# A change to a kernel

A Trainium2 kernel in raw Bass. Each change is traced through the code before it is run; then its result is given, and at the end why.

## The inputs

The reference program's inputs, by name, type and shape:

~~~text
x: float32 [1, 256, 512]
ctx_1024: float32 [1, 25088, 512]
L0_xattn_Wq: float32 [128, 512]
L0_xattn_bq: float32 [128]
L0_xattn_Wk: float32 [128, 512]
L0_xattn_bk: float32 [128]
L0_xattn_Wv: float32 [512, 512]
L0_xattn_bv: float32 [512]
L0_attn_W_kv_down: float32 [512, 128]
L0_attn_W_k_up: float32 [128, 512]
L0_attn_W_v_up: float32 [128, 512]
L0_attn_W_q: float32 [512, 512]
L0_attn_W_q_rope: float32 [512, 32]
L0_attn_W_k_rope: float32 [128, 32]
L0_attn_W_o: float32 [512, 512]
L0_ffn_gate_w: float32 [8, 512]
L0_ffn_wg: float32 [8, 512, 128]
L0_ffn_wu: float32 [8, 512, 128]
L0_ffn_wd: float32 [8, 128, 512]
~~~

## The kernel

This version passes the check below. Parts that the changes do not touch are left out, as marked.

~~~python
from contextlib import ExitStack
import concourse.bass as bass
from concourse import mybir
ALU = mybir.AluOpType
ACT = mybir.ActivationFunctionType
F32 = mybir.dt.float32
F32R = mybir.dt.float32r
BF16 = mybir.dt.bfloat16
U32 = mybir.dt.uint32
AX_X = mybir.AxisListType.X
P = 128
T = 256
D = 512
TILE = 2048
EPS = 1e-5
SC = 1.0 / float(P) ** 0.5
HALF = (slice(0, TILE // 2), slice(TILE // 2, TILE))
UNITS = [(0, list(range(8))), (1, list(range(4))), (0, list(range(8, 16)))] + \
    [(1, list(range(4 * k, 4 * k + 4))) for k in range(1, 4)]
NU = len(UNITS)
class Steps:
    def __init__(self, sem, names, inc=1):
        self.sem, self.names, self.inc, self.done = sem, list(names), inc, 0
        self.value = {n: inc * (i + 1) for i, n in enumerate(self.names)}
        assert len(self.value) == len(self.names)
    def of(self, name):
        return self.sem, self.value[name]
    def mark(self, name):
        assert self.names[self.done] == name, (self.names[self.done], name)
        self.done += 1
        return self.sem, self.inc
class Named:
    pass
def half(r):
    return slice(r * P, r * P + P)
def flat(t):
    return t.rearrange("p a b -> p (a b)")
def signals(nc, ctx, NB):
    def steps(name, names, inc=1):
        return Steps(ctx.enter_context(nc.semaphore("s_" + name)), names, inc)
# ... lines 41 to 86 left out
        steps(n, range(2)) for n in ("hqh", "hql", "ck", "ckv", "qr", "kr", "k", "v", "ve"))
# ... lines 88 to 95 left out
    s.wta = steps("wta", [(0, 0), (2, 0), (3, 0), (4, 0), (5, 0), (5, 1)])
    s.wtv = steps("wtv", [(0, 1), (1, 0), (1, 1), (2, 1), (3, 1), (4, 1)])
    s.pv = steps("pv", range(NU))
    s.rc = steps("rc", [("inv", 0), ("wide", 0), ("inv", 1), ("wide", 1)])
    s.rr, s.rrs, s.ah, s.ae, s.al, s.wo = (steps(n, range(2)) for n in ("rr", "rr_s", "ah", "ae", "al", "wo"))
    s.lneh, s.lnel, s.lg = (steps(n, range(2)) for n in ("lne_h", "lne_l", "lg"))
    s.gt = steps("gt", [(n, r) for r in range(2) for n in ("copy", "max", "index", "float", "hot")])
    rk = [(0, 0), (0, 1), (1, 0), (1, 1)]
    s.gu = steps("gu", [(r, k, j) for r, k in rk for j in range(2)])
    s.gm, s.g2, s.it, s.ti, s.ith, s.itl = (steps(n, rk) for n in ("gm", "g2", "it", "ti", "ith", "itl"))
    s.wdh, s.wdl = (steps(n, range(4)) for n in ("wdh", "wdl"))
    s.wd = steps("wd", [(0, 0), (0, 1), (1, 0), (1, 1, 0), (1, 1, 1)])
    s.x2 = steps("x2", ["x"])
    s.o = steps("o", range(3))
    return s
def program(nc, x, ctxn, ctxt, wkt, wqt, wvt, bqk, bv, kvd, kup, vup, wq, qrope, krope, wo, gate, wg, wu, wd,
            cossin, ident, mask, iota, out):
    NB = ctxn.shape[0] // D
    last = NB - 1
    with ExitStack() as ctx:
        s = signals(nc, ctx, NB)
        def sb(name, shape, dt=F32):
            return ctx.enter_context(nc.sbuf_tensor(name, shape, dt))
        def several(name, n, shape, dt=F32):
            with ExitStack() as group:
                return [group.enter_context(nc.sbuf_tensor(f"{name}{i}", shape, dt)) for i in range(n)]
        def once(name, shape, dt=F32):
            with nc.sbuf_tensor(name, shape, dt) as t:
                return t
        ps = [ctx.enter_context(nc.psum_tensor(f"ps{i}", [P, 1024], F32)) for i in range(4)]
        def bank(i):
            return ps[i // 2][:, 512 * (i % 2):512 * (i % 2) + 512]
        bqk_s = sb("bqk_s", [P, 2])
        id_s = sb("id_s", [P, P])
# ... lines 130 to 139 left out
        zcol = sb("zcol", [P, 2])
        wz = once("wz", [P, 512], BF16)
        zsum = sb("zsum", [P, T])
        one_s = sb("one_s", [P, 1])
        eps_s = sb("eps_s", [P, 1])
        w_s = several("w", 4, [P, 512])
        wvh = sb("wvh", [P, 4, D], F32R)
        aT, _ = several("aT", 2, [P, 4, T])
        aTl, aTh = several("aTs", 2, [P, 4, T], F32R)
        wvl = sb("wvl", [P, 4, D], F32R)
        bv_s = sb("bv_s", [P, D])
        kvd_s = sb("kvd_s", [P, 4, P])
        kup_s = sb("kup_s", [P, D])
        vup_s = sb("vup_s", [P, D])
        qr_s = sb("qr_s", [P, 4, P])
        kr_s = sb("kr_s", [P, P])
# ... lines 156 to 158 left out
        io_s = sb("io_s", [P, 8])
# ... lines 160 to 167 left out
        ixf = sb("ixf", [P, 2])
        oh = sb("oh", [P, 2, 8])
        stream = ExitStack()
        def sm(name, shape, dt=F32):
            return stream.enter_context(nc.sbuf_tensor(name, shape, dt))
# ... lines 173 to 205 left out
        def sa(name, shape, dt=F32):
            return att.enter_context(nc.sbuf_tensor(name, shape, dt))
# ... lines 208 to 212 left out
        rt = rtx.enter_context(nc.sbuf_tensor("rt", [32, 3, 2, T], F32))
        cs2 = rtx.enter_context(nc.sbuf_tensor("cs2", [64, 2, T], F32))
        rtx.close()
        wT = [sa(f"wT{i}", [P, 512]) for i in range(4)]
        att.close()
        gm = [sb(f"gm{i}", [P, 512]) for i in range(2)]
        g2 = [sb(f"g2{i}", [P, 512]) for i in range(2)]
        it = [sb(f"it{i}", [P, 512]) for i in range(2)]
        ith = [sb(f"ith{i}", [P, 512], F32R) for i in range(2)]
        itl = [sb(f"itl{i}", [P, 512], F32R) for i in range(2)]
        o_s = sb("o_s", [P, 2, D])
        wq0 = zf
        wst = flat(h_s[:])
        x1, y_s = x_s, h_s
        xr = x.rearrange("a (r p) d -> p (a r) d", p=P)
        outr = out.rearrange("a (r p) d -> p (a r) d", p=P)
        ctn = ctxn.rearrange("(b p j) d -> b p (j d)", p=P, j=4)
        late = [(kvd_s[:], kvd), (qr_s[:], qrope), (kr_s[:], krope), (kup_s[:], kup), (vup_s[:], vup),
                (gate_s[:], gate), (cs_s[:], cossin), (mk_s[:], mask), (io_s[:], iota), (bv_s[:], bv)]
        ups = [tuple(flat(t[:, 2 * k:2 * k + 2]) for t in (wvt, wvh, wvl)) for k in range(2)]
        ups += [tuple(flat(t[:, c]) for t in m) for m in ((wg, wgh, wgl), (wu, wuh, wul)) for c in range(4)]
        mv = st[:, 12:16].rearrange("p (r k) -> p r k", r=2)
        SB, TB = ((4, 6), (5, 7)), (0, 3)
        UB, IB = ((5, 7), (4, 0)), (3, 6)
        SIDES = ((2, slice(0, T)), (5, slice(T, D)))
        def stat(k, n=2):
            return st[:, k:k + n]
        def col(m, k, n=1):
            return st[:, 32 * (m % 2) + k:32 * (m % 2) + k + n]
        def raw_t(b):
            return raw1 if b == 1 else rawt
        def raw_n(b, k):
            return wst if (b, k) == (1, 1) else rawn[:, HALF[k]]
        def t_landed(b, k):
            return (s.dtb if b == 1 else s.dt)[k]
        def n_landed(b, k):
            return s.dn0 if k == 0 else s.dn1b if b == 1 else s.dn1
        def n_part(parts, spare, b, k):
            return spare[:, HALF[1]] if (b, k) == (last, 1) else parts[(2 * b + k) % 3][:]
        def up_turn(b):
            i = (b - 17) // 2
            return i if b >= 17 and b % 2 == 1 and i < len(ups) else None
        def chunks(bk):
            return bank(bk).rearrange("p (c n) -> p c n", c=4)
        def sbank(p, u):
            return bank(SB[p % 2][u])
        def weights_t(p, u):
            return (s.wta if (p, u) in s.wta.value else s.wtv).of((p, u))
# ... lines 261 to 263 left out
            def load_t(b, k):
                e.dma_start(raw_t(b)[:, HALF[k]], ctxt[b][:, HALF[k]]).then_inc(*t_landed(b, k).mark(b))
            def load_n(b, k):
                e.dma_start(raw_n(b, k), ctn[b][:, HALF[k]]).then_inc(*n_landed(b, k).mark(b))
            def t_split(b, k):
                e.wait_ge(*s.th.of((b, k)))
                e.wait_ge(*s.tl.of((b, k)))
            def n_split(b, k):
                e.wait_ge(*s.nh.of((b, k)))
                e.wait_ge(*s.nl.of((b, k)))
# ... lines 274 to 326 left out
        def _(e):
            e.memset(wz[:], 0.0).then_inc(*s.wz.mark("wz"))
            e.memset(zacc[:], 0.0).then_inc(*s.pz.mark("zacc"))
            e.memset(one_s[:], 1.0).then_inc(*s.pz.mark("one"))
        @block.scalar
        def _(e):
            def copy(dst, src, scale=1.0):
                return e.activation(dst, src, ACT.Copy, scale=scale)
            def table(fn, c=1):
                return e.activation(sq[0:1, c:c + 1], sq[0:1, 0:1], fn)
            def split_t(b, k):
                e.wait_ge(*t_landed(b, k).of(b))
                if b == 1:
                    e.wait_ge(*s.kw.of(k))
                    e.wait_ge(*s.tl.of((0, k)))
                copy(th[:, HALF[k]], raw_t(b)[:, HALF[k]]).then_inc(*s.th.mark((b, k)))
            def split_n(b, k):
                e.wait_ge(*n_landed(b, k).of(b))
                if k == 0 and b >= 2:
                    e.wait_ge(*s.av.of(b - 2))
                if k == 1 and 1 <= b < last:
                    e.wait_ge(*s.avh.of(b - 1))
                copy(n_part(nh, th, b, k), raw_n(b, k)).then_inc(*s.nh.mark((b, k)))
            def key_part(b):
                e.wait_ge(*s.kp.of(b))
                e.activation(kph[:], bank(b % 2), ACT.Identity, bias=bqk_s[:, 1:2]).then_inc(*s.kph.mark(b))
            def weights(b):
                for g in range(2):
                    e.wait_ge(*s.s.of((b, g)))
                    if b and g == 0:
                        e.wait_ge(*s.zl.of(b - 1))
                        e.wait_ge(*s.za.of(b - 1))
                    gs = slice(512 * g, 512 * g + 512)
                    e.activation(zf[:, gs], bank(2 + g), ACT.Sigmoid, scale=SC).then_inc(*s.zf.mark((b, g)))
                e.wait_ge(*s.zf.of((b, 1)))
                copy(zh[b % 2][:], zf[:]).then_inc(*s.zh.mark(b))
            def query_weights(k):
                if k == 0:
                    e.wait_ge(*s.dwq2.of("w"))
                e.wait_ge(*s.th.of((last, k)))
                e.wait_ge(*s.tl.of((last, k)))
                n = slice(2 * k, 2 * k + 2)
                copy(flat(wqh[:, n]), flat(wq_s[:, n]), -0.125).then_inc(*s.wqh.mark(k))
# ... lines 370 to 410 left out
            def sum_turned(step, r, c, bk):
                e.wait_ge(*s.yt.of(step))
                copy(yTh[:, c, half(r)], chunks(bk)[:, c]).then_inc(*s.yt_e.mark(step))
            def output_weights(k):
                n = slice(2 * k, 2 * k + 2)
                copy(flat(woh[:, n]), flat(wo_s[:, n])).then_inc(*s.woh.mark(k))
            def root(m):
                e.wait_ge(*s.ln.of(("aggr", m)))
                e.activation(col(m, 14), col(m, 9), ACT.Sqrt, bias=eps_s[:]).then_inc(*s.lnq.mark(m))
            def key_copies(r, bk, part):
                src = bank(bk).rearrange("p (t n) -> p t n", t=4)
                for i in part:
                    copy(ka[64 * (i % 2):64 * (i % 2) + 32, i // 2::2, half(r)],
                         src[32 * i:32 * i + 32]).then_inc(*s.ka.mark((r, i)))
            def value_copy(r, bk):
                e.wait_ge(*s.v.of(r))
                copy(v_s[:, r, :], bank(bk)).then_inc(*s.ve.mark(r))
            def latent(r, bk):
                e.wait_ge(*s.ck.of(r))
                copy(ckv[:, half(r)], bank(bk)[:, 0:P]).then_inc(*s.ckv.mark(r))
            def query_copies(t, bk):
                e.wait_ge(*s.q.of(t))
                for i in (0, 2):
                    copy(qa[64 * (i % 2):64 * (i % 2) + 32, 2 * t + i // 2, :],
                         bank(bk)[32 * i:32 * i + 32, 0:T]).then_inc(*s.qaa.mark((t, i)))
# ... lines 436 to 458 left out
            e.wait_ge(*s.lne_a.of(1))
            copy(hqh[:, :, half(1)], hT[:, :, half(1)]).then_inc(*s.hqh.mark(1))
            e.wait_ge(*s.k.of(0))
            key_copies(0, 4, range(1))
# ... lines 463 to 485 left out
            def weights_out(p, u):
                e.wait_ge(*s.tr.of((p, u)))
                if p >= 2:
                    e.wait_ge(*s.pv.of(p - 2))
                copy(wT[2 * (p % 2) + u][:], bank(TB[u])).then_inc(*s.wta.mark((p, u)))
# ... lines 491 to 511 left out
            def norm_high(r, bk):
                e.wait_ge(*s.lnt.of(2 + r))
                copy(hTh[:, :, half(r)], chunks(bk), 2.0).then_inc(*s.lneh.mark(r))
            def norm_full(r, bk):
                e.wait_ge(*s.lnel.of(r))
                copy(hT[:, :, half(r)], chunks(bk), 2.0).then_inc(*s.lne_a.mark(2 + r))
            def down_high(k):
                e.wait_ge(*s.dwd[k % 2].of(k))
                copy(flat(wdh[:, 2 * k:2 * k + 2]), wds[k % 2][:]).then_inc(*s.wdh.mark(k))
            def square(r, k):
                e.wait_ge(*s.gm.of((r, k)))
                if r:
                    e.wait_ge(*s.it.of((r - 1, k)))
                e.activation(g2[k][:], gm[k][:], ACT.Square).then_inc(*s.g2.mark((r, k)))
            def turned(r, k):
                e.wait_ge(*s.ti.of((r, k)))
                if r:
                    e.wait_ge(*s.wd.of((r - 1, k)))
                copy(ith[k][:], bank(IB[k])).then_inc(*s.ith.mark((r, k)))
            norm_high(0, 6)
            norm_full(0, 6)
            root(3)
            e.wait_ge(*s.wo.of(1))
            down_high(0)
            down_high(1)
            square(0, 0)
            norm_high(1, 2)
            norm_full(1, 2)
            square(0, 1)
            turned(0, 0)
            down_high(2)
            square(1, 0)
            turned(0, 1)
            down_high(3)
            turned(1, 0)
            square(1, 1)
            turned(1, 1)
        @block.vector
        def _(e):
            def split_t(b, k):
                n = HALF[k]
                e.wait_ge(*t_landed(b, k).of(b))
                e.wait_ge(*s.th.of((b, k)))
                if b == 1:
                    e.wait_ge(*(s.kl.of("kl") if k == 0 else s.kp.of(0)))
                e.tensor_tensor(tl[:, n], raw_t(b)[:, n], th[:, n], ALU.subtract).then_inc(*s.tl.mark((b, k)))
            def split_n(b, k):
                e.wait_ge(*n_landed(b, k).of(b))
                e.wait_ge(*s.nh.of((b, k)))
                if k == 0 and b >= 2:
                    e.wait_ge(*s.av.of(b - 2))
                if k == 1 and 1 <= b < last:
                    e.wait_ge(*s.avh.of(b - 1))
                if (b, k) == (last, 1):
                    e.wait_ge(*s.kp.of(last))
                e.tensor_tensor(n_part(nl, tl, b, k), raw_n(b, k), n_part(nh, th, b, k),
                                ALU.subtract).then_inc(*s.nl.mark((b, k)))
            def key_part(b):
                e.wait_ge(*s.kph.of(b))
                e.scalar_tensor_tensor(out=kpl[:], in0=bank(b % 2), scalar=bqk_s[:, 1:2], in1=kph[:],
                                       op0=ALU.add, op1=ALU.subtract).then_inc(*s.kpl.mark(b))
            def weights(b):
                e.wait_ge(*s.zh.of(b))
                e.tensor_tensor(zl[b % 2][:], zf[:], zh[b % 2][:], ALU.subtract).then_inc(*s.zl.mark(b))
            def weight_sum(b):
                e.wait_ge(*s.zf.of((b, 1)))
                e.wait_ge(*(s.za.of(b - 1) if b else s.pz.of("zacc")))
                e.tensor_tensor(zacc[:], zacc[:], zf[:], ALU.add).then_inc(*s.za.mark(b))
            def query_weights(k):
                n = slice(2 * k, 2 * k + 2)
                e.wait_ge(*s.wqh.of(k))
                e.scalar_tensor_tensor(out=flat(wql[:, n]), in0=flat(wq_s[:, n]), scalar=-0.125, in1=flat(wqh[:, n]),
                                       op0=ALU.mult, op1=ALU.subtract).then_inc(*s.wql.mark(k))
            e.memset(eps_s[:], EPS).then_inc(*s.eps.mark("eps"))
            e.memset(sq[:], 1.0).then_inc(*s.sq0.mark("sq"))
# ... lines 587 to 591 left out
            e.wait_ge(*s.ln.of(("aggr", "first", 1)))
            e.tensor_scalar(stat(16), mv[:, :, 1], EPS, None, ALU.add).then_inc(*s.ln.mark("eps"))
            e.wait_ge(*s.lnq.of("first"))
            e.reciprocal(stat(20), stat(18)).then_inc(*s.ln.mark("rec"))
            e.wait_ge(*s.ln.of("rec"))
            e.tensor_tensor(stat(22), stat(16), stat(20), ALU.mult).then_inc(*s.ln.mark("mul"))
            e.wait_ge(*s.ln.of("mul"))
            e.tensor_tensor(stat(24), stat(22), stat(18), ALU.add).then_inc(*s.ln.mark("add"))
            e.wait_ge(*s.ln.of("add"))
            e.reciprocal(stat(26), stat(24)).then_inc(*s.ln.mark("inv"))
            e.wait_ge(*s.ln.of("inv"))
            for r in range(2):
                e.tensor_scalar(h_s[:, r, :], x_s[:, r, :], mv[:, r, 0:1], stat(26 + r, 1),
                                ALU.subtract, ALU.mult).then_inc(*s.lnh.mark(("first", r)))
            e.wait_ge(*s.wkh.of("w"))
            e.tensor_tensor(wkl[:], wk_s[:], wkh[:], ALU.subtract).then_inc(*s.wkl.mark("w"))
            split_t(0, 0)
            e.wait_ge(*s.lnt.of(("first", 1)))
            e.tensor_scalar(hT[:, :, P:T], chunks(7), 2.0, None, ALU.mult).then_inc(*s.lne_v.mark("first"))
            split_t(0, 1)
            split_n(0, 0)
            e.wait_ge(*s.qph.of("q"))
            e.scalar_tensor_tensor(out=qpl[:], in0=bank(6)[:, 0:T], scalar=bqk_s[:, 0:1], in1=qph[:],
                                   op0=ALU.add, op1=ALU.subtract).then_inc(*s.qpl.mark("q"))
            key_part(0)
            split_t(1, 0)
# ... lines 618 to 651 left out
            def output_weights(k):
                n = slice(2 * k, 2 * k + 2)
                e.wait_ge(*s.woh.of(k))
                e.tensor_tensor(flat(wol[:, n]), flat(wo_s[:, n]), flat(woh[:, n]), ALU.subtract).then_inc(*s.wol.mark(k))
            def norm_stats(m, bk):
                r = m % 2
                e.tensor_tensor(x1[:, r, :], bank(bk), x1[:, r, :], ALU.add).then_inc(*s.x1.mark(m))
                e.wait_ge(*s.x1.of(m))
                e.bn_stats(col(m, 0, 6), x1[:, r, :]).then_inc(*s.ln.mark(("stats", m)))
                e.wait_ge(*s.ln.of(("stats", m)))
                e.bn_aggr(col(m, 8, 2), col(m, 0, 6)).then_inc(*s.ln.mark(("aggr", m)))
                e.wait_ge(*s.ln.of(("aggr", m)))
                e.tensor_scalar(col(m, 12), col(m, 9), EPS, None, ALU.add).then_inc(*s.ln.mark(("eps", m)))
# ... lines 665 to 676 left out
            def query_low(r):
                e.wait_ge(*s.hqh.of(r))
                e.tensor_tensor(hql[:, :, half(r)], hT[:, :, half(r)], hqh[:, :, half(r)],
                                ALU.subtract).then_inc(*s.hql.mark(r))
# ... lines 681 to 691 left out
            def spread(r, u):
                n = half(r)
                if u == 0:
                    e.wait_ge(*s.rt.of((r, 2)))
                d = qk[64 * u + 32:64 * u + 64, :, n].rearrange("p (w s) n -> p w s n", w=2)
                a = rt[:, 2, :, n].rearrange("p w (o n) -> p w o n", o=1).to_broadcast([32, 2, 8, P])
                e.tensor_copy(d, a).then_inc(*s.ro.mark((r, u)))
            def query_copies(t, bk):
                e.wait_ge(*s.q.of(t))
                for i in (1, 3):
                    e.tensor_copy(qa[64 * (i % 2):64 * (i % 2) + 32, 2 * t + i // 2, :],
                                  bank(bk)[32 * i:32 * i + 32, 0:T]).then_inc(*s.qav.mark((t, i)))
# ... lines 704 to 708 left out
            for r in range(2):
                e.scalar_tensor_tensor(out=x_s[:, r, :], in0=bv_s[:], scalar=zcol[:, r:r + 1], in1=x_s[:, r, :],
                                       op0=ALU.mult, op1=ALU.add).then_inc(*s.xb.mark(r))
            output_weights(0)
            e.wait_ge(*s.xp.of(0))
# ... lines 714 to 717 left out
            e.wait_ge(*s.lnt.of(0))
            e.tensor_scalar(hT[:, :, half(0)], chunks(0), 2.0, None, ALU.mult).then_inc(*s.lne_v.mark(0))
            output_weights(1)
            query_low(0)
# ... lines 722 to 724 left out
            e.wait_ge(*s.lnt.of((1, 1)))
            e.tensor_scalar(hT[:, 0:2, half(1)], chunks(0)[:, 0:2], 2.0, None, ALU.mult).then_inc(*s.lne_v.mark(1))
            rope(0, 2)
            query_low(1)
# ... lines 729 to 735 left out
            def maxima(p):
                c = 4 // (UNITS[p][0] + 1)
                for u in range(2):
                    e.wait_ge(*s.ss.of((p, u)))
                    e.tensor_reduce(sm_s[:, 2 * p + u, 4:4 + c], sbank(p, u).rearrange("p (c n) -> p c n", c=c),
                                    AX_X, ALU.min).then_inc(*s.mx.mark((p, u)))
            def weights_out(p, u):
                e.wait_ge(*s.tr.of((p, u)))
                if p in (2, 3):
                    e.wait_ge(*s.pv.of(p - 2))
                e.tensor_copy(wT[2 * (p % 2) + u][:], bank(TB[u])).then_inc(*s.wtv.mark((p, u)))
            def sums(qt):
                p = max(p for p in range(NU) if UNITS[p][0] == qt)
                e.wait_ge(*s.ex.of((p, 1, 3 if qt == 0 else 1)))
                e.reciprocal(einv[:, qt, :], esum[:, qt, :]).then_inc(*s.rc.mark(("inv", qt)))
                e.wait_ge(*s.rc.of(("inv", qt)))
                e.tensor_copy(eexp, einv[:, qt, :].rearrange("p (h o) -> p h o", o=1).to_broadcast([P, 16, 32])
                              ).then_inc(*s.rc.mark(("wide", qt)))
            src = [bank(1 + qt).rearrange("p (t n) -> p t n", t=4) for qt in range(2)]
            r4 = rr[:].rearrange("p (t n) -> p t n", t=4)
            def out_high(qt):
                e.wait_ge(*s.rrs.of(qt))
                e.wait_ge(*s.pv.of(2 if qt == 0 else 5))
                e.tensor_tensor(aTh[:, :, half(qt)], src[qt], r4, ALU.mult).then_inc(*s.ah.mark(qt))
            def out_low(qt):
                n = half(qt)
                e.tensor_tensor(aT[:, :, n], src[qt], r4, ALU.mult).then_inc(*s.ae.mark(qt))
                e.wait_ge(*s.ae.of(qt))
                e.tensor_tensor(aTl[:, :, n], aT[:, :, n], aTh[:, :, n], ALU.subtract).then_inc(*s.al.mark(qt))
            maxima(0)
            query_copies(2, 2)
            maxima(1)
            query_copies(3, 1)
            weights_out(0, 1)
            maxima(2)
            weights_out(1, 0)
            weights_out(1, 1)
            maxima(3)
            weights_out(2, 1)
# ... lines 775 to 787 left out
            def norm_low(r, bk):
                n = half(r)
                e.wait_ge(*s.lneh.of(r))
                e.scalar_tensor_tensor(out=hTl[:, :, n], in0=chunks(bk), scalar=2.0, in1=hTh[:, :, n],
                                       op0=ALU.mult, op1=ALU.subtract).then_inc(*s.lnel.mark(r))
            def down_low(k):
                n = slice(2 * k, 2 * k + 2)
                e.wait_ge(*s.wdh.of(k))
                e.tensor_tensor(flat(wdl[:, n]), wds[k % 2][:], flat(wdh[:, n]), ALU.subtract).then_inc(*s.wdl.mark(k))
            def route(r, bk):
                e.wait_ge(*s.lg.of(r))
                e.tensor_copy(lg[:, r, :], bank(bk)[:, 0:8]).then_inc(*s.gt.mark(("copy", r)))
                e.wait_ge(*s.gt.of(("copy", r)))
                e.max(mx[:, r, :], lg[:, r, :]).then_inc(*s.gt.mark(("max", r)))
                e.wait_ge(*s.gt.of(("max", r)))
                e.max_index(ix[:, r, :], mx[:, r, :], lg[:, r, :]).then_inc(*s.gt.mark(("index", r)))
                e.wait_ge(*s.gt.of(("index", r)))
                e.tensor_copy(ixf[:, r:r + 1], ix[:, r, 0:1]).then_inc(*s.gt.mark(("float", r)))
                e.wait_ge(*s.gt.of(("float", r)))
                e.tensor_scalar(oh[:, r, :], io_s[:], ixf[:, r:r + 1], None, ALU.is_equal).then_inc(*s.gt.mark(("hot", r)))
            def square(r, k):
                hot = oh[:, r, 4 * k:4 * k + 4].rearrange("p (e o) -> p e o", o=1).to_broadcast([P, 4, P])
                e.wait_ge(*s.gu.of((r, k, 0)))
                if k == 0:
                    e.wait_ge(*s.gt.of(("hot", r)))
                if r:
                    e.wait_ge(*s.it.of((r - 1, k)))
                e.scalar_tensor_tensor(out=gm[k][:].rearrange("p (e n) -> p e n", e=4),
                                       in0=bank(UB[k][0]).rearrange("p (e n) -> p e n", e=4), scalar=0.0, in1=hot,
                                       op0=ALU.max, op1=ALU.mult).then_inc(*s.gm.mark((r, k)))
            def inter(r, k):
                e.wait_ge(*s.g2.of((r, k)))
                e.wait_ge(*s.gu.of((r, k, 1)))
                if r:
                    e.wait_ge(*s.ti.of((r - 1, k)))
                e.tensor_tensor(it[k][:], bank(UB[k][1]), g2[k][:], ALU.mult).then_inc(*s.it.mark((r, k)))
            def turned(r, k):
                e.wait_ge(*s.ith.of((r, k)))
                e.tensor_tensor(itl[k][:], bank(IB[k]), ith[k][:], ALU.subtract).then_inc(*s.itl.mark((r, k)))
            def result(i, r, step, b, cols):
                e.wait_ge(*s.wd.of(step))
                e.tensor_tensor(o_s[:, r, cols], b, x1[:, r, cols], ALU.add).then_inc(*s.o.mark(i))
            norm_low(0, 6)
            e.wait_ge(*s.wo.of(1))
            norm_stats(3, 1)
            norm_rows(3)
            down_low(0)
            down_low(1)
            route(0, 3)
            square(0, 0)
            norm_low(1, 2)
            inter(0, 0)
            square(0, 1)
            inter(0, 1)
            route(1, 1)
            turned(0, 0)
            down_low(2)
            square(1, 0)
            turned(0, 1)
            inter(1, 0)
            down_low(3)
            e.wait_ge(*s.wd.of((0, 0)))
            turned(1, 0)
            square(1, 1)
            inter(1, 1)
            result(0, 0, (0, 1), bank(1), slice(0, D))
            turned(1, 1)
            e.wait_ge(*s.wd.of((1, 0)))
            e.tensor_tensor(x1[:, 1, :], bank(7), x1[:, 1, :], ALU.add).then_inc(*s.x2.mark("x"))
            e.wait_ge(*s.x2.of("x"))
            for i, (b, cols) in enumerate(SIDES):
                result(1 + i, 1, (1, 1, i), bank(b)[:, 0:T], cols)
        @block.tensor
        def _(e):
            def mm(o, w, x, start, stop):
                return e.matmul(o, w, x, start=start, stop=stop)
            KEYS = [(wkh, th), (wkl, th), (wkh, tl)]
            def key(b, i, c):
                w, t = KEYS[i]
                return mm(bank(b % 2), w[:, c * P:(c + 1) * P], t[:, c * 512:(c + 1) * 512],
                          (i, c) == (0, 0), (i, c) == (2, 3))
            def keys(b):
                for i in range(3):
                    for c in range(4):
                        if c % 2 == 0 and i != 1:
                            e.wait_ge(*(s.th if i == 0 else s.tl).of((b, c // 2)))
                        m = key(b, i, c)
                m.then_inc(*s.kp.mark(b))
            def score(b, i, j):
                k, w = [(kph, qph), (kph, qpl), (kpl, qph)][i]
                return mm(bank(2 + j // 2)[:, T * (j % 2):T * (j % 2) + T], k[:, j * P:(j + 1) * P], w[:],
                          i == 0 and j % 2 == 0, i == 2 and j % 2 == 1)
            def scores(b):
                e.wait_ge(*s.kph.of(b))
                e.wait_ge(*s.zf.of((b - 1, 1)))
                for j in range(4):
                    for i in range(3):
                        if (i, j) == (2, 0):
                            e.wait_ge(*s.kpl.of(b))
                        m = score(b, i, j)
                    if j % 2:
                        m.then_inc(*s.s.mark((b, j // 2)))
            def value(b, j, r, i):
                z, parts, spare = [(zh, nh, th), (zl, nh, th), (zh, nl, tl)][i]
                n = n_part(parts, spare, b, j // 2)[:, (j % 2) * D:(j % 2) * D + D]
                return mm(bank(4 + r), z[b % 2][:, j * T + r * P:j * T + r * P + P], n,
                          (b, i, j) == (0, 0, 0), (b, r, i, j) in ((last, 0, 1, 3), (last, 1, 2, 3)))
            def value_waits(b, k, i):
                if i == 0:
                    if k == 0:
                        e.wait_ge(*s.zh.of(b))
                    e.wait_ge(*s.nh.of((b, k)))
                elif i == 2:
                    e.wait_ge(*s.nl.of((b, k)))
                elif k == 0:
                    e.wait_ge(*s.zl.of(b))
# ... lines 904 to 932 left out
            def last_values(r):
                for i in (0, 2, 1):
                    for j in range(4):
                        if j == 0:
                            value_waits(last, 0, i)
                        if j == 2 and i != 1:
                            value_waits(last, 1, i)
                        m = value(last, j, r, i)
                return m
            def transposes(src, r, bk):
                for k in range(4):
                    m = e.transpose(bank(bk)[:, k * P:(k + 1) * P], src[:, r, k * P:(k + 1) * P], id_s[:])
                return m
# ... lines 946 to 1008 left out
            def project_v(r, bk):
                for i, (t, w) in enumerate(((yTh, wvh), (yTh, wvl), (yTl, wvh))):
                    for c in range(4):
                        if i != 1 and c % 2 == 0:
                            e.wait_ge(*(s.yt_l if i else s.yt_e).of((1, c // 2) if r else 0))
                        m = mm(bank(bk), t[:, c, half(r)], w[:, c, :], (i, c) == (0, 0), (i, c) == (2, 3))
                m.then_inc(*s.xp.mark(r))
            def project(o, w, n):
                for c in range(4):
                    m = mm(o, w[:, c, :], hT[:, c, n], c == 0, c == 3)
                return m
# ... lines 1020 to 1030 left out
            def values_up(r, b_v, k):
                w = slice(T * k, T * k + T)
                return mm(bank(b_v)[:, w], ckv[:, half(r)], vup_s[:, w], k == 0, k == 1)
            def query(t, bk):
                n = half(t)
                for i, (w, h) in enumerate(((wqh, hqh), (wql, hqh), (wqh, hql))):
                    if t == 0:
                        for step in ((s.hqh, s.wqh), (s.wql,), (s.hql,))[i]:
                            e.wait_ge(*step.of(1))
                    for c in range(4):
                        m = mm(bank(bk)[:, 0:T], w[:, c, n], h[:, c, :], (i, c) == (0, 0), (i, c) == (2, 3))
                m.then_inc(*s.q.mark(t))
# ... lines 1043 to 1074 left out
            for k in range(4):
                e.transpose(bank(0 if k < 2 else 7)[:, k * P:(k + 1) * P], h_s[:, 1, k * P:(k + 1) * P],
                            id_s[:]).then_inc(*s.lnt.mark((1, k)))
            values_up(0, 6, 1).then_inc(*s.v.mark(0))
            e.wait_ge(*s.lne_v.of(1))
# ... lines 1080 to 1086 left out
            def head_scores(p):
                qt, heads = UNITS[p]
                n = P * (qt + 1)
                for i, h in enumerate(heads):
                    u, k = h % 2, i // 2
                    rows = slice(64 * u, 64 * u + 64)
                    mm(sbank(p, u)[:, n * k:n * k + n], qa[rows, h // 2, half(qt)], ka[rows, h // 2, 0:n],
                       i < 2, False)
                c = 512 // n
                for u in range(2):
                    o = sbank(p, u).rearrange("p (c n) -> p c n", c=c)[:, :, n - P:n]
                    mm(o, mk_s[:, 1, :], mk_s[:, 0:1, :].to_broadcast([P, c, P]), False, True).then_inc(*s.ss.mark((p, u)))
            def weights_turn(p):
                for u in range(2):
                    e.wait_ge(*s.ex.of((p, u, 4 // (UNITS[p][0] + 1) - 1)))
                    if p:
                        e.wait_ge(*weights_t(p - 1, u))
                    for c in range(4):
                        m = e.transpose(bank(TB[u])[:, c * P:c * P + P], w_s[2 * (p % 2) + u][:, c * P:c * P + P], id_s[:])
                    m.then_inc(*s.tr.mark((p, u)))
            def head_values(p):
                qt, heads = UNITS[p]
                for kt in range(qt + 1):
                    for i, h in enumerate(heads):
                        u, t, d = h % 2, h // 4, 32 * (h % 4)
                        c = (i // 2) * (qt + 1) + kt
                        m = mm(bank(1 + qt)[d:d + 32, t * P:t * P + P], v_s[:, kt, 32 * h:32 * h + 32],
                               wT[2 * (p % 2) + u][:, c * P:c * P + P], (t, kt) == (0, 0), (t, kt) == (3, qt))
                m.then_inc(*s.pv.mark(p))
            def sums_spread(qt, bk):
                e.wait_ge(*s.rc.of(("wide", qt)))
                for t in range(4):
                    m = mm(bank(bk)[:, P * t:P * t + P], eexp[:, 4 * t:4 * t + 4, :].rearrange("p h o -> p (h o)"),
                           id_s[:], t == 0, t == 3)
                m.then_inc(*s.rr.mark(qt))
            def project_o(r, bk):
                n = half(r)
                e.wait_ge(*s.ah.of(r))
                for i, (t, w) in enumerate(((aTh, woh), (aTh, wol), (aTl, woh))):
                    if i == 2:
                        e.wait_ge(*s.al.of(r))
                    for c in range(4):
                        m = mm(bank(bk), t[:, c, n], w[:, c, :], (i, c) == (0, 0), (i, c) == (2, 3))
                m.then_inc(*s.wo.mark(r))
            e.wait_ge(*s.qaa.of((1, 2)))
            e.wait_ge(*s.qav.of((1, 3)))
            e.wait_ge(*s.ro.of((0, 1)))
            e.wait_ge(*s.ka.of((0, 3)))
            e.wait_ge(*s.ve.of(0))
            head_scores(0)
            e.wait_ge(*s.ro.of((1, 1)))
            e.wait_ge(*s.ka.of((1, 3)))
            head_scores(1)
            query(3, 1)
            e.wait_ge(*s.ve.of(1))
            weights_turn(0)
            e.wait_ge(*s.qaa.of((3, 2)))
            e.wait_ge(*s.qav.of((3, 3)))
            head_scores(2)
            e.wait_ge(*weights_t(0, 0))
# ... lines 1147 to 1154 left out
            head_values(2)
            e.wait_ge(*weights_t(3, 0))
            sums_spread(0, 0)
            head_scores(5)
            e.wait_ge(*s.rrs.of(0))
            weights_turn(4)
            e.wait_ge(*s.wol.of(1))
            project_o(0, 6)
            head_values(3)
            weights_turn(5)
            head_values(4)
            sums_spread(1, 4)
            e.wait_ge(*weights_t(5, 1))
            head_values(5)
            def logits(r, bk):
                e.wait_ge(*s.lne_a.of(2 + r))
                for c in range(4):
                    m = mm(bank(bk)[:, 0:8], hT[:, c, half(r)], gate_s[:, c, :], c == 0, c == 3)
                m.then_inc(*s.lg.mark(r))
            def experts_up(r, k, j):
                wh, wl = ((wgh, wgl), (wuh, wul))[j]
                n = 0
                for c in range(4):
                    for w, h in ((wh, hTh), (wl, hTh), (wh, hTl)):
                        n += 1
                        m = mm(bank(UB[k][j]), h[:, c, half(r)], flat(w[:, c, 4 * k:4 * k + 4, :]), n == 1, n == 12)
                m.then_inc(*s.gu.mark((r, k, j)))
            def turn(r, k):
                e.wait_ge(*s.it.of((r, k)))
                for c in range(4):
                    m = e.transpose(bank(IB[k])[:, c * P:c * P + P], it[k][:, c * P:c * P + P], id_s[:])
                m.then_inc(*s.ti.mark((r, k)))
            def down(r, k, o, cols, wait_weights=False):
                e.wait_ge(*s.ith.of((r, k)))
                e.wait_ge(*s.itl.of((r, k)))
                for i in range(4):
                    x_ = 4 * k + i
                    if wait_weights and i % 2 == 0:
                        e.wait_ge(*s.wdl.of(x_ // 2))
                    n = half(i)
                    for j, (t, w) in enumerate(((ith, wdh), (ith, wdl), (itl, wdh))):
                        m = mm(o, t[k][:, n], w[:, x_, cols], (x_, j) == (0, 0) or (r, x_, j) == (1, 4, 0),
                               (x_, j) == (7, 2) or (r, x_, j) == (1, 3, 2))
                return m
            e.wait_ge(*s.lnh.of(2))
            e.wait_ge(*s.x1.of(2))
            transposes(h_s, 0, 6).then_inc(*s.lnt.mark(2))
            e.wait_ge(*s.ae.of(0))
            project_o(1, 1)
# ... lines 1204 to 1211 left out
            e.wait_ge(*s.rrs.of(1))
            experts_up(0, 1, 0)
            experts_up(0, 1, 1)
            e.wait_ge(*s.lnel.of(1))
            e.wait_ge(*s.x1.of(3))
            logits(1, 1)
            e.wait_ge(*s.gt.of(("copy", 0)))
            turn(0, 0)
            e.wait_ge(*s.gm.of((0, 0)))
            experts_up(1, 0, 0)
            turn(0, 1)
            experts_up(1, 0, 1)
            e.wait_ge(*s.gt.of(("copy", 1)))
            down(0, 0, bank(1), slice(0, D), True).then_inc(*s.wd.mark((0, 0)))
            e.wait_ge(*s.gm.of((0, 1)))
            experts_up(1, 1, 0)
            turn(1, 0)
            experts_up(1, 1, 1)
            down(0, 1, bank(1), slice(0, D), True).then_inc(*s.wd.mark((0, 1)))
            turn(1, 1)
            down(1, 0, bank(7), slice(0, D)).then_inc(*s.wd.mark((1, 0)))
            e.wait_ge(*s.gm.of((1, 0)))
            for i, (b, cols) in enumerate(SIDES):
                down(1, 1, bank(b)[:, 0:T], cols).then_inc(*s.wd.mark((1, 1, i)))
def kernel(**inputs):
    import numpy as np
    import concourse.bacc as bacc
    from concourse.bass_utils import run_bass_kernel_spmd
    import ml_dtypes
    i = {k: np.asarray(v) for k, v in inputs.items()}
    c = np.ascontiguousarray
    def chunked(w):
        return c(w.reshape(4, P, -1).transpose(1, 0, 2))
    ctx = i["ctx_1024"][0]
    nb = ctx.shape[0] // D
    qr, kr = i["L0_attn_W_q_rope"], i["L0_attn_W_k_rope"]
    def swapped(w):
        s = np.concatenate([w[:, 16:], w[:, :16]], 1)
        return np.concatenate([w, s, w, s], 1)
    inv = np.float32(1.0) / np.power(np.float32(10000.0), np.arange(0, 32, 2, dtype=np.float32) / np.float32(32.0))
    fr = np.outer(np.arange(T, dtype=np.float32), inv).astype(np.float32)
    cos, sin = np.cos(fr).T.astype(np.float32), np.sin(fr).T.astype(np.float32)
    eye = np.eye(P, dtype=np.float32)
    mask = np.where(np.triu(np.ones((P, P), bool), 1), np.float32(1e30), np.float32(0.0))
    arrays = {
        "x": c(i["x"]),
        "ctxn": c(ctx),
        "ctxt": c(ctx.reshape(nb, P, 4, 4, P).transpose(0, 4, 3, 2, 1)).reshape(nb, P, TILE),
        "wkt": chunked(i["L0_xattn_Wk"].T).reshape(P, 512),
        "wqt": chunked(i["L0_xattn_Wq"].T).reshape(P, 512),
        "wvt": chunked(i["L0_xattn_Wv"].T),
        "bqk": c(np.stack([i["L0_xattn_bq"], i["L0_xattn_bk"]], 1)),
        "bv": c(np.broadcast_to(i["L0_xattn_bv"][None], (P, D))),
        "kvd": chunked(i["L0_attn_W_kv_down"]),
        "kup": c(i["L0_attn_W_k_up"]),
        "vup": c(i["L0_attn_W_v_up"]),
        "wq": chunked(i["L0_attn_W_q"]),
        "qrope": chunked(swapped(qr)),
        "krope": c(swapped(kr)),
        "wo": chunked(i["L0_attn_W_o"]),
        "gate": chunked(i["L0_ffn_gate_w"].T),
        "wg": c(i["L0_ffn_wg"].reshape(8, 4, P, P).transpose(2, 1, 0, 3)),
        "wu": c(i["L0_ffn_wu"].reshape(8, 4, P, P).transpose(2, 1, 0, 3)),
        "wd": c(i["L0_ffn_wd"].transpose(1, 0, 2)),
        "cossin": c(np.concatenate([cos, cos, -sin, sin], 0)),
        "ident": eye,
        "mask": c(np.stack([mask, eye], 1).astype(ml_dtypes.bfloat16)),
        "iota": c(np.tile(np.arange(8, dtype=np.float32), (P, 1))),
    }
    nc = bacc.Bacc("TRN2", target_bir_lowering=False, num_devices=1)
    feed, args = {}, []
    for name, a in arrays.items():
        feed[f"in_{name}"] = a
        args.append(nc.dram_tensor(f"in_{name}", a.shape, mybir.dt.from_np(a.dtype), kind="ExternalInput").ap())
    args.append(nc.dram_tensor("out_0", (1, T, D), F32, kind="ExternalOutput").ap())
    program(nc, *args)
    r = run_bass_kernel_spmd(nc, [feed], core_ids=[0])
    return r.results[0]["out_0"]
~~~

## The check

Each version is built for the chip and then run in the instruction-level simulator with its race detector on. The run must end, and the outputs must be finite and agree with the reference within bounds. A version can fail by a data race, a semaphore race, a deadlock, NaN or inf, wrong values, a read of memory that it has not written, or a refusal by the build. The simulator fills memory that was never written with NaN and refuses most reads of bytes that still belong to an earlier tile.

## Change 1, to the kernel above

~~~diff
--- before.py
+++ after.py
@@ -99,12 +99,14 @@
     s.rc = steps("rc", [("inv", 0), ("wide", 0), ("inv", 1), ("wide", 1)])
     s.rr, s.rrs, s.ah, s.ae, s.al, s.wo = (steps(n, range(2)) for n in ("rr", "rr_s", "ah", "ae", "al", "wo"))
     s.lneh, s.lnel, s.lg = (steps(n, range(2)) for n in ("lne_h", "lne_l", "lg"))
-    s.gt = steps("gt", [(n, r) for r in range(2) for n in ("copy", "max", "index", "float", "hot")])
+    s.gt = steps("gt", [(n, r) for r in range(2) for n in ("copy", "max", "index", "float", "hot", "wide")])
     rk = [(0, 0), (0, 1), (1, 0), (1, 1)]
     s.gu = steps("gu", [(r, k, j) for r, k in rk for j in range(2)])
-    s.gm, s.g2, s.it, s.ti, s.ith, s.itl = (steps(n, rk) for n in ("gm", "g2", "it", "ti", "ith", "itl"))
+    s.gm, s.g2, s.it, s.fold = (steps(n, rk) for n in ("gm", "g2", "it", "fold"))
+    s.ti, s.tih, s.til, s.om = (steps(n, range(2)) for n in ("ti", "tih", "til", "om"))
+    s.ith, s.itl = (steps(n, [(r, g) for r in range(2) for g in range(4)]) for n in ("ith", "itl"))
     s.wdh, s.wdl = (steps(n, range(4)) for n in ("wdh", "wdl"))
-    s.wd = steps("wd", [(0, 0), (0, 1), (1, 0), (1, 1, 0), (1, 1, 1)])
+    s.wd = steps("wd", [0, (1, "wide"), (1, 0), (1, 1)])
     s.x2 = steps("x2", ["x"])
     s.o = steps("o", range(3))
     return s
@@ -143,9 +145,11 @@
         one_s = sb("one_s", [P, 1])
         eps_s = sb("eps_s", [P, 1])
         w_s = several("w", 4, [P, 512])
+        hot = several("hot", 2, [P, 8, P])
         wvh = sb("wvh", [P, 4, D], F32R)
         aT, _ = several("aT", 2, [P, 4, T])
         aTl, aTh = several("aTs", 2, [P, 4, T], F32R)
+        ith = several("ith", 2, [P, 8, P], F32R)
         wvl = sb("wvl", [P, 4, D], F32R)
         bv_s = sb("bv_s", [P, D])
         kvd_s = sb("kvd_s", [P, 4, P])
@@ -217,9 +221,12 @@
         att.close()
         gm = [sb(f"gm{i}", [P, 512]) for i in range(2)]
         g2 = [sb(f"g2{i}", [P, 512]) for i in range(2)]
-        it = [sb(f"it{i}", [P, 512]) for i in range(2)]
-        ith = [sb(f"ith{i}", [P, 512], F32R) for i in range(2)]
-        itl = [sb(f"itl{i}", [P, 512], F32R) for i in range(2)]
+        it = sb("it", [P, 9, P])
+        itc = [sb(f"itc{i}", [P, P]) for i in range(2)]
+        ixw = [sb(f"ixw{i}", [P, P]) for i in range(2)]
+        tih = [sb(f"tih{i}", [P, P], F32R) for i in range(2)]
+        til = [sb(f"til{i}", [P, P]) for i in range(2)]
+        itl = [sb(f"itl{i}", [P, 8, P], F32R) for i in range(2)]
         o_s = sb("o_s", [P, 2, D])
         wq0 = zf
         wst = flat(h_s[:])
@@ -234,6 +241,7 @@
         mv = st[:, 12:16].rearrange("p (r k) -> p r k", r=2)
         SB, TB = ((4, 6), (5, 7)), (0, 3)
         UB, IB = ((5, 7), (4, 0)), (3, 6)
+        IC = (bank(3)[:, P:2 * P], bank(3)[:, 2 * P:3 * P])
         SIDES = ((2, slice(0, T)), (5, slice(T, D)))
         def stat(k, n=2):
             return st[:, k:k + n]
@@ -523,11 +531,9 @@
                 if r:
                     e.wait_ge(*s.it.of((r - 1, k)))
                 e.activation(g2[k][:], gm[k][:], ACT.Square).then_inc(*s.g2.mark((r, k)))
-            def turned(r, k):
-                e.wait_ge(*s.ti.of((r, k)))
-                if r:
-                    e.wait_ge(*s.wd.of((r - 1, k)))
-                copy(ith[k][:], bank(IB[k])).then_inc(*s.ith.mark((r, k)))
+            def turned(r):
+                e.wait_ge(*s.ti.of(r))
+                copy(tih[r][:], bank(IB[r])[:, 0:P]).then_inc(*s.tih.mark(r))
             norm_high(0, 6)
             norm_full(0, 6)
             root(3)
@@ -538,14 +544,12 @@
             norm_high(1, 2)
             norm_full(1, 2)
             square(0, 1)
-            turned(0, 0)
             down_high(2)
             square(1, 0)
-            turned(0, 1)
+            turned(0)
             down_high(3)
-            turned(1, 0)
             square(1, 1)
-            turned(1, 1)
+            turned(1)
         @block.vector
         def _(e):
             def split_t(b, k):
@@ -764,8 +768,8 @@
                 e.tensor_tensor(aTl[:, :, n], aT[:, :, n], aTh[:, :, n], ALU.subtract).then_inc(*s.al.mark(qt))
             maxima(0)
             query_copies(2, 2)
+            query_copies(3, 1)
             maxima(1)
-            query_copies(3, 1)
             weights_out(0, 1)
             maxima(2)
             weights_out(1, 0)
@@ -805,6 +809,7 @@
                 e.tensor_copy(ixf[:, r:r + 1], ix[:, r, 0:1]).then_inc(*s.gt.mark(("float", r)))
                 e.wait_ge(*s.gt.of(("float", r)))
                 e.tensor_scalar(oh[:, r, :], io_s[:], ixf[:, r:r + 1], None, ALU.is_equal).then_inc(*s.gt.mark(("hot", r)))
+                e.tensor_copy(ixw[r][:], ixf[:, r:r + 1].to_broadcast([P, P])).then_inc(*s.gt.mark(("wide", r)))
             def square(r, k):
                 hot = oh[:, r, 4 * k:4 * k + 4].rearrange("p (e o) -> p e o", o=1).to_broadcast([P, 4, P])
                 e.wait_ge(*s.gu.of((r, k, 0)))
@@ -819,11 +824,30 @@
                 e.wait_ge(*s.g2.of((r, k)))
                 e.wait_ge(*s.gu.of((r, k, 1)))
                 if r:
-                    e.wait_ge(*s.ti.of((r - 1, k)))
-                e.tensor_tensor(it[k][:], bank(UB[k][1]), g2[k][:], ALU.mult).then_inc(*s.it.mark((r, k)))
-            def turned(r, k):
-                e.wait_ge(*s.ith.of((r, k)))
-                e.tensor_tensor(itl[k][:], bank(IB[k]), ith[k][:], ALU.subtract).then_inc(*s.itl.mark((r, k)))
+                    e.wait_ge(*s.fold.of((r - 1, k)))
+                e.tensor_tensor(flat(it[:, 4 * k:4 * k + 4]), bank(UB[k][1]), g2[k][:], ALU.mult).then_inc(*s.it.mark((r, k)))
+            def fold(r, k):
+                e.wait_ge(*s.it.of((r, k)))
+                if k:
+                    e.wait_ge(*s.fold.of((r, 0)))
+                o, a = (itc[r][:], it[:, 4:9, :]) if k else (it[:, 8, :], it[:, 0:4, :])
+                e.tensor_reduce(o, a.rearrange("p e n -> p n e"), AX_X, ALU.add).then_inc(*s.fold.mark((r, k)))
+            def hot_turned(r):
+                e.wait_ge(*s.ti.of(0))
+                a = IC[r].rearrange("p (o n) -> p o n", o=1).to_broadcast([P, 8, P])
+                n = io_s[:].rearrange("p (e o) -> p e o", o=1).to_broadcast([P, 8, P])
+                e.tensor_tensor(hot[r][:], a, n, ALU.is_equal).then_inc(*s.om.mark(r))
+            def turned(r):
+                e.wait_ge(*s.tih.of(r))
+                e.tensor_tensor(til[r][:], bank(IB[r])[:, 0:P], tih[r][:], ALU.subtract).then_inc(*s.til.mark(r))
+            def dealt(r, g):
+                w = slice(2 * g, 2 * g + 2)
+                if g == 0:
+                    e.wait_ge(*s.om.of(r))
+                    e.wait_ge(*s.til.of(r))
+                for o, a, step in ((ith, tih, s.ith), (itl, til, s.itl)):
+                    a = a[r][:].rearrange("p (o n) -> p o n", o=1).to_broadcast([P, 2, P])
+                    e.tensor_tensor(o[r][:, w, :], hot[r][:, w, :], a, ALU.mult).then_inc(*step.mark((r, g)))
             def result(i, r, step, b, cols):
                 e.wait_ge(*s.wd.of(step))
                 e.tensor_tensor(o_s[:, r, cols], b, x1[:, r, cols], ALU.add).then_inc(*s.o.mark(i))
@@ -837,26 +861,33 @@
             square(0, 0)
             norm_low(1, 2)
             inter(0, 0)
+            fold(0, 0)
             square(0, 1)
             inter(0, 1)
+            fold(0, 1)
             route(1, 1)
-            turned(0, 0)
             down_low(2)
             square(1, 0)
-            turned(0, 1)
             inter(1, 0)
+            hot_turned(0)
+            turned(0)
+            for g in range(4):
+                dealt(0, g)
             down_low(3)
-            e.wait_ge(*s.wd.of((0, 0)))
-            turned(1, 0)
+            hot_turned(1)
             square(1, 1)
+            fold(1, 0)
             inter(1, 1)
-            result(0, 0, (0, 1), bank(1), slice(0, D))
-            turned(1, 1)
-            e.wait_ge(*s.wd.of((1, 0)))
+            fold(1, 1)
+            turned(1)
+            for g in range(4):
+                dealt(1, g)
+            result(0, 0, 0, bank(1), slice(0, D))
+            e.wait_ge(*s.wd.of((1, "wide")))
             e.tensor_tensor(x1[:, 1, :], bank(7), x1[:, 1, :], ALU.add).then_inc(*s.x2.mark("x"))
             e.wait_ge(*s.x2.of("x"))
             for i, (b, cols) in enumerate(SIDES):
-                result(1 + i, 1, (1, 1, i), bank(b)[:, 0:T], cols)
+                result(1 + i, 1, (1, i), bank(b)[:, 0:T], cols)
         @block.tensor
         def _(e):
             def mm(o, w, x, start, stop):
@@ -1134,10 +1165,10 @@
             e.wait_ge(*s.ka.of((0, 3)))
             e.wait_ge(*s.ve.of(0))
             head_scores(0)
+            query(3, 1)
             e.wait_ge(*s.ro.of((1, 1)))
             e.wait_ge(*s.ka.of((1, 3)))
             head_scores(1)
-            query(3, 1)
             e.wait_ge(*s.ve.of(1))
             weights_turn(0)
             e.wait_ge(*s.qaa.of((3, 2)))
@@ -1158,9 +1189,9 @@
             head_scores(5)
             e.wait_ge(*s.rrs.of(0))
             weights_turn(4)
+            head_values(3)
             e.wait_ge(*s.wol.of(1))
             project_o(0, 6)
-            head_values(3)
             weights_turn(5)
             head_values(4)
             sums_spread(1, 4)
@@ -1179,22 +1210,16 @@
                         n += 1
                         m = mm(bank(UB[k][j]), h[:, c, half(r)], flat(w[:, c, 4 * k:4 * k + 4, :]), n == 1, n == 12)
                 m.then_inc(*s.gu.mark((r, k, j)))
-            def turn(r, k):
-                e.wait_ge(*s.it.of((r, k)))
-                for c in range(4):
-                    m = e.transpose(bank(IB[k])[:, c * P:c * P + P], it[k][:, c * P:c * P + P], id_s[:])
-                m.then_inc(*s.ti.mark((r, k)))
-            def down(r, k, o, cols, wait_weights=False):
-                e.wait_ge(*s.ith.of((r, k)))
-                e.wait_ge(*s.itl.of((r, k)))
-                for i in range(4):
-                    x_ = 4 * k + i
-                    if wait_weights and i % 2 == 0:
+            def down(r, o, experts, cols, wait_weights=False):
+                for x_ in experts:
+                    if cols.start == 0 and x_ % 2 == 0:
+                        e.wait_ge(*s.ith.of((r, x_ // 2)))
+                        e.wait_ge(*s.itl.of((r, x_ // 2)))
+                    if wait_weights and x_ % 2 == 0:
                         e.wait_ge(*s.wdl.of(x_ // 2))
-                    n = half(i)
                     for j, (t, w) in enumerate(((ith, wdh), (ith, wdl), (itl, wdh))):
-                        m = mm(o, t[k][:, n], w[:, x_, cols], (x_, j) == (0, 0) or (r, x_, j) == (1, 4, 0),
-                               (x_, j) == (7, 2) or (r, x_, j) == (1, 3, 2))
+                        m = mm(o, t[r][:, x_, :], w[:, x_, cols], (x_, j) == (experts[0], 0) and not (r == 0 and x_),
+                               (x_, j) == (experts[-1], 2) and not (r == 0 and x_ < 7))
                 return m
             e.wait_ge(*s.lnh.of(2))
             e.wait_ge(*s.x1.of(2))
@@ -1215,24 +1240,25 @@
             e.wait_ge(*s.lnel.of(1))
             e.wait_ge(*s.x1.of(3))
             logits(1, 1)
-            e.wait_ge(*s.gt.of(("copy", 0)))
-            turn(0, 0)
             e.wait_ge(*s.gm.of((0, 0)))
             experts_up(1, 0, 0)
-            turn(0, 1)
+            e.wait_ge(*s.it.of((0, 0)))
             experts_up(1, 0, 1)
-            e.wait_ge(*s.gt.of(("copy", 1)))
-            down(0, 0, bank(1), slice(0, D), True).then_inc(*s.wd.mark((0, 0)))
-            e.wait_ge(*s.gm.of((0, 1)))
+            e.wait_ge(*s.fold.of((0, 1)))
+            e.wait_ge(*s.gt.of(("wide", 1)))
+            e.transpose(bank(IB[0])[:, 0:P], itc[0][:], id_s[:])
+            for r in range(2):
+                m = e.transpose(IC[r], ixw[r][:], id_s[:])
+            m.then_inc(*s.ti.mark(0))
             experts_up(1, 1, 0)
-            turn(1, 0)
             experts_up(1, 1, 1)
-            down(0, 1, bank(1), slice(0, D), True).then_inc(*s.wd.mark((0, 1)))
-            turn(1, 1)
-            down(1, 0, bank(7), slice(0, D)).then_inc(*s.wd.mark((1, 0)))
-            e.wait_ge(*s.gm.of((1, 0)))
+            down(0, bank(1), range(4), slice(0, D), True)
+            e.wait_ge(*s.fold.of((1, 1)))
+            e.transpose(bank(IB[1])[:, 0:P], itc[1][:], id_s[:]).then_inc(*s.ti.mark(1))
+            down(0, bank(1), range(4, 8), slice(0, D), True).then_inc(*s.wd.mark(0))
+            down(1, bank(7), range(6), slice(0, D)).then_inc(*s.wd.mark((1, "wide")))
             for i, (b, cols) in enumerate(SIDES):
-                down(1, 1, bank(b)[:, 0:T], cols).then_inc(*s.wd.mark((1, 1, i)))
+                down(1, bank(b)[:, 0:T], range(6, 8), cols).then_inc(*s.wd.mark((1, i)))
 def kernel(**inputs):
     import numpy as np
     import concourse.bacc as bacc
~~~

### Trace

1. Hunks in order.
 - `signals`: `gt` gains "wide"; `ti, tih, til, om` are per r; `fold` per (r,k); `ith, itl` per (r,g); `wd` becomes `[0, (1, "wide"), (1, 0), (1, 1)]`.
 - `hot = several(...)` goes after `w_s`; `ith = several(...)` after `aTl, aTh`.
 - `it` becomes [P,9,P]; `itc`, `ixw`, `tih`, `til` are new; `itl` becomes 2 x [P,8,P].
 - `IC` is bank 3, columns 128:256 and 256:384.
 - ACT: `turned(r)` copies `bank(IB[r])[:, 0:P]` into `tih`; the order of calls changes.
 - DVE: `query_copies(3, 1)` moves before `maxima(1)`; `ixw` copy, `fold`, `hot_turned`, `turned`, `dealt` are added; the tail is reordered.
 - PE: `query(3, 1)` moves before `head_scores(1)`; `head_values(3)` before `project_o(0, 6)`; `turn` is removed, `down` rewritten, tail reordered.

2. Are marks issued in the declared order? `gt`: each `route` ends hot, wide. `fold`: (0,0),(0,1),(1,0),(1,1). `om`, `til`, `tih`, `ti`: 0 then 1. `ith` and `itl`: (0,0)..(0,3), then (1,0)..(1,3). `wd`: 0, (1,"wide"), (1,0), (1,1). `pv`: `head_values(2)`, (3), (4), (5). No assertion trips.

3. Placement. `several` closes its group on return, so its tensors give their space back: `w` is 4 x 2048 = 8192 B and `wvh` is 4*512*4 = 8192 B, an intended overlay. `hot` is 2 x 4096 = 8192 B, over the same bytes; `ith` is 8192 B over `aT`, `aTl`, `aTh` and `wvl`. Can `hot` be written while `w_s` is still read? `hot_turned` waits `s.ti.of(0)`, which PE raises after `weights_turn(5)`; the Trainium skill's TensorE page says matmuls complete in program order. Can `dealt` overwrite `aTh` or `aTl`? `project_o(1, 1)` precedes the same `ti`. Both close on `e.wait_ge(*s.ti.of(0))`.

4. Late region growth: `it` +512, `itc`, `ixw`, `tih`, `til` 4 x 1024, `ith` -4096, `itl` +4096, net 4608 B. The total cannot be formed, since much allocation is left out. Those bytes lie after `att.close()`; the first new-name write, `ixw[0]`, follows `lg(0)`, after PE's `head_values(5)` and `project_o(1, 1)`, whose `ah`/`al` waits also finish the DVE reads of `rr`.

5. `fold` by hand. `fold(0,0)` reduces `it[:, 0:4, :]` viewed "p n e" into `it[:, 8, :]`. `fold(0,1)` reads `it[:, 4:9, :]`, after `it(0,1)` and `fold(0,0)`, so all nine slots are written. `inter(1,0)` rewrites slots 0:4 after `fold(0,0)`; `inter(1,1)` rewrites 4:8 after `fold(0,1)`. Does `fold(1,0)` overwrite slot 8 while `fold(0,1)` still reads it? DVE has by then passed `ti(0)`, and PE raised that after `e.wait_ge(*s.fold.of((0, 1)))`. Unchosen experts contribute zeros through `oh`, so the sum is the chosen expert's value.

6. `hot_turned` and `dealt`: `ixw` repeats the index along 128 columns, its transpose gives the token's index on every partition, and comparing with `io_s` gives a mask per expert. Each masked `tih`/`til` block is the old per-expert transposed block. `hot_turned` has one PSUM input; `dealt` has two SBUF inputs, both starting at partition 0. Both are legal, and the arithmetic matches.

7. `down`: r=0 starts only at (0,0), as `not (r == 0 and x_)` bars (4,0); stop comes only at (7,2). Between the halves PE writes bank 6, leaving bank 1's group alone. r=1 covers experts 0..5 in bank 7, and 6,7 in banks 2 and 5. The second side skips the `ith` waits, but the first side waited on (1,3). Counts agree.

8. Bank reuse on PE. Bank 5 waits `gm(0,0)`; bank 7 waits `it(0,0)`; banks 4 and 0 are covered by `fold(0,1)`, which follows `it(0,1)`, hence `g2` and `gm`. Bank 1 is covered by `gt` "wide" 1, after `("copy", 1)`; bank 3 by that too. Banks 5 and 7 for `down(1)` follow `fold(1,1)`, reached through `fold(1,0)` and `it(1,0)`. The removed `gm(0,1)`, `gm(1,0)` and `("copy", 0)` waits are thus implied.

9. Is there a cycle? DVE reaches `hot_turned(0)` needing `ti(0)`, which needs `fold(0,1)` and "wide" 1, both earlier on DVE. `turned(0)` needs ACT's copy, behind `square(1,0)`, already met by `inter(1,0)`. `down_low(3)` needs `down_high(3)`, behind that copy. `turned(1)` needs `ti(1)`, which needs `down(0, ...range(4))`, fed by `dealt(0, 0..1)`, and `fold(1,1)`, all earlier. The second half of `down(0)` has `wdl(3)`. No cycle.

10. `query(3, 1)` now writes bank 1 before the waits on `ro(1,1)` and `ka(1,3)`. Was either wait protecting bank 1? The earlier user of bank 1 is in left-out lines; no verdict. DVE order agrees with PE: `q(3)` before `ss(1,u)`. It writes `qa` slots 6 and 7, while `head_scores(0)` reads slots 0..3. `head_values(3)` is after `weights_turn(4)`, which waits both `weights_t(3, u)`; this move closes.

11. Who reads bank 3 after `ti(0)`? PE put both `itc[0]`'s transpose (columns 0:128) and the `IC` blocks (128:384) into it, and raises one `ti(0)`. ACT: `e.wait_ge(*s.ti.of(r))`, then `copy(tih[r][:], bank(IB[r])[:, 0:P])`, bank 3, all 128 partitions. DVE: `hot_turned(0)` waits only `e.wait_ge(*s.ti.of(0))`, then reads `IC[0]`, bank 3, all partitions. Does anything order the two? DVE's wait for `tih(0)` is in `turned(0)`, after `hot_turned(0)`; ACT never waits `om(0)`. Nothing does.

12. Does read against read count? The Trainium skill's PSUM page states that two different engines on one bank and quadrant collide, ScalarE-read with VectorE-read included, at disjoint columns too, and readers get wrong data. The printed code respects this elsewhere: `norm_full` waits `lnel` before rereading `chunks(bk)`, though it uses nothing `norm_low` writes; `query_copies` gives ACT and DVE different 32-partition groups; the `(1, k)` transposes are split over banks 0 and 7 for two readers.

13. Can timing keep them apart? ACT begins at `ti(0)`. DVE is then finishing `inter(1,0)`, released by `gu(1,0,1)`, only three transposes earlier in PE's list unless a wait intervenes, and then issues a 1024-element read of bank 3. Overlap is possible and near, and no semaphore excludes it. `hot_turned(1)` is safe, after `turned(0)` has waited `tih(0)`; `turned(1)` on ACT reads bank 6, which DVE reads only after `tih(1)`.

14. Weighing: values, counts, aliases and progress close. The fault found is ACT's `turned(0)` against DVE's `hot_turned(0)` on bank 3. Whether the detector reports two reads is the remaining doubt; bank 1 at `query(3, 1)` is a second, unresolved place. The forecast is a PSUM bank conflict, reported as a data race.

Verdict before the run: it fails with a data race (chance of passing: 35 in 100).

### Result

The version failed with a data race.

~~~text
PsumBankConflict: PSUM bank conflict (core 0): Activation READ(ps1) and the earlier DVE READ(ps1) both use PSUM bank 3, partitions 0-31, and nothing orders them: the earlier instruction is DVE instruction #488 and engine Activation is only synchronized with DVE instructions through #486.
Prior Instruction I-3195 : DVE TensorTensor wait:S[s_ti]>=1 out=[dt.float32@hot0_set:[[1024, 128], [1, 1024]]] in=[dt.float32@ps1_set+640:[[1024, 128], [0, 8], [1, 128]], dt.float32@io_s_set:[[8, 128], [1, 8], [0, 128]]] op=AluOpType.is_equal  update:S[s_om]++1
Current Instruction I-1868 : ACT Activation wait:S[s_ti]>=1 out=[dt.float32r@tih0_set:[[128, 128], [1, 128]]] in=[dt.float32@ps1_set+512:[[1024, 128], [1, 128]], 0, 1, 0] func=ActivationFunctionType.Copy  update:S[s_tih]++1
~~~

## Trying a fix

Step 11 found it. DVE instruction #488 is `hot_turned(0)`, reading ps1+640; the Activation copy into `tih0` reads ps1+512 in the same bank 3. Both wait only `s_ti` >= 1. Calling DVE's `turned(0)` first puts its `tih(0)` wait ahead of both `IC` reads.

~~~diff
--- before.py
+++ after.py
@@ -870,6 +870,6 @@
             square(1, 0)
             inter(1, 0)
+            turned(0)
             hot_turned(0)
-            turned(0)
             for g in range(4):
                 dealt(0, g)
~~~

DVE now passes `tih(0)`, hence the end of ACT's bank 3 read, before any `IC` read. ACT's copy needs only `ti(0)` and work already met, so no cycle appears. `dealt(0, 0)` still has both `om(0)` and `til(0)`, and no count or space changes. Bank 6 already follows this order. The remaining risk is a later overlay or value fault among the masked blocks and the split `down` groups that the first stop hid. Chance of passing: 84 in 100.

The patched version passed the check.

The run confirms that DVE's `turned(0)`, called first, orders the two reads of bank 3; the patched version was not run on a chip. The patch cures the fault and adds no wait, but gives up any overlap of ACT's copy with `hot_turned(0)`. Another place to mend is ACT's `turned(0)`, with a wait for `om(0)` and the old order on DVE.

## Why change 1 failed

The PSUM page of the Trainium skill has the rule: two engines may not use one bank and quadrant unordered, reads included. Before the change, DVE's `turned` waited `s.ith`, which ACT's copy of that bank raised. On a chip, the page measured ScalarE-read against VectorE-read as a collision with error 1004 and mostly wrong data; harm follows if the reads overlap, not run for this kernel.

The trace in hindsight. The forecast was right. Steps 11 and 12 decided it, and both hold. The result settles step 14's doubt whether the detector reports two reads.

Step 10's open place, bank 1 at `query(3, 1)`, rests on left-out lines. The patched version has the same order, so the checker accepts it. Step 12's "two readers" for banks 0 and 7 also needs a left-out line, since only DVE's read of bank 0 is printed.

To carry over. When a change puts several PE results into one PSUM bank under one semaphore step, list every engine that step releases. If ScalarE and VectorE both read that bank in the same 32-partition quadrant, look for a wait ordering them, even when the columns are disjoint and neither writes.
